# A change to a kernel

A Trainium2 kernel in raw Bass. Each change is traced through the code before it is run; then its result is given, and at the end why.

## The inputs

From the reference program:

~~~python
kernel_name = 'mk_adj_resnorm_d4_adj_r2_6e0825'
~~~

The reference program's inputs, by name, type and shape:

~~~text
x: float32 [8, 1024, 64]
adj: float32 [1024, 1024]
L0_gnn_H: float32 [1024, 64]
L0_gnn_W: float32 [64, 64]
L0_gnn_W_ind: float32 [64, 64]
L0_gnn_a_node: float32 [64]
L0_gnn_a_gn: float32 [64]
L0_gnn_a_ge: float32 [64]
L0_gnn_fcW: float32 [64, 128]
L0_gnn_fcb: float32 [128]
L0_gnn_av: float32 [128]
L1_gnn_Wh: float32 [8, 64, 128]
L1_gnn_bh: float32 [8, 128]
L1_gnn_W_out: float32 [1024, 64]
L1_gnn_b_out: float32 [64]
L2_gnn_intervention_value: float32 [1, 64]
L2_gnn_W1: float32 [64, 128]
L2_gnn_b1: float32 [64]
L2_gnn_W2: float32 [64, 64]
L2_gnn_b2: float32 [64]
L3_gnn_W: float32 [64, 64]
L3_gnn_a: float32 [128]
~~~

## The kernel

This version passes the check below. Parts that the changes do not touch are left out, as marked.

~~~python
from contextlib import ExitStack
import numpy as np
import concourse.bass as bass
from concourse import mybir
F32 = mybir.dt.float32
F16 = mybir.dt.float16
BF16 = mybir.dt.bfloat16
I32 = mybir.dt.int32
ACT = mybir.ActivationFunctionType
ALU = mybir.AluOpType
AX = mybir.AxisListType
P = 128
B, N, D = 8, 1024, 64
NT = N // P
HEADS, HID = 8, 128
E = 64
HALF = 512
NEG = -1.0e30
LOWEST = -3.0e38
SPLIT = 4096.0
# ... lines 21 to 23 left out
FREE = 1
# ... lines 25 to 27 left out
    def sb(self, name, shape, dt=F32):
        return self.ctx.enter_context(self.nc.sbuf_tensor(self.tag + name, shape, dt))
    def ps(self, name, shape, dt=F32):
        return self.ctx.enter_context(self.nc.psum_tensor(self.tag + name, shape, dt))
    def sem(self, name):
        if not self.sems:
            self.ctx.callback(self.clear)
        self.sems.append(self.nc.alloc_semaphore(self.tag + name))
        return self.sems[-1]
# ... lines 37 to 39 left out
def cols(i, width=P):
    return slice(i * width, (i + 1) * width)
def apart(eng, c):
    eng.sem_inc(c["passed"], 1)
# ... lines 44 to 63 left out
            def _(sp):
                for dst, src in pairs:
                    sp.dma_start(dst, src).then_inc(loaded, 16)
                sp.wait_ge(loaded, 16 * len(pairs))
def layer_norm(nc, X, tag, pairs=(), out=None):
# ... lines 69 to 77 left out
        S = {k: m.sem("ln_" + k + tag) for k in ("sum", "mean", "centred", "centred_pool", "squared", "square_sum",
                                                 "var", "std", "rstd", "done", "done_pool", "stored")}
# ... lines 80 to 86 left out
        DVE, POOL = slice(0, GD), slice(GD, G)
# ... lines 88 to 170 left out
        ones = m.sb("ones0", [P, P])
# ... lines 172 to 193 left out
        def each_lane(eng, steps, ahead=()):
# ... lines 195 to 209 left out
        S = {k: m.sem("l0_" + k) for k in (
            "projected", "projected_n", "projected_c", "projected_g", "ht_copied", "slope", "lrelu", "h_copied", "masked", "nmax", "alpha_exp", "alpha_inv", "alpha", "alphaT_ps",
            "alphaT", "agg_ps", "agg", "agg_exp", "agg_relu", "he", "edge_ps", "q", "Tse", "beta_t", "beta32",
            "beta_hi", "beta", "se_ps", "c_lg", "c_max", "c_sub", "c_exp", "c_sum", "c_inv", "c_ready",
            "cT_ps", "batch")}
# ... lines 215 to 465 left out
                    dve.tensor_scalar(out=st["neg"][:, t, :], in0=adj[:, t % 2, :], scalar1=0.0, scalar2=NEG,
                                      op0=ALU.is_equal, op1=ALU.mult).then_inc(deg_part, 1)
# ... lines 468 to 504 left out
def l0_edges(nc, st, gT, y):
    J = E // 2
    RING = 4
# ... lines 508 to 517 left out
        psA = m.ps("psA", [D, N])
        sel = m.sem("sel_step")
        c_loaded = [m.sem(f"edge_c_loaded{k}") for k in range(RING)]
        S = {k: m.sem("edge_" + k) for k in ("beta", "v", "relu", "exp", "elu", "y", "summed", "g")}
# ... lines 522 to 678 left out
        S = {k: m.sem("comb_" + k) for k in ("ind", "g", "tr", "indT", "fc1", "fc2", "tanh1", "tanh2", "t", "diff", "w", "w1",
                                             "gN", "d", "d2", "d3", "x")}
# ... lines 681 to 688 left out
            def _(sp):
                sp.dma_start(X[:, :, :, :], w["x"]).then_inc(x_loaded, 16)
# ... lines 691 to 772 left out
def layer0(nc, w, c, X):
    with ExitStack() as ctx:
# ... lines 775 to 787 left out
        st["crows"] = nc.dram_tensor("coef_rows", [B * E, N], F32).ap()
# ... lines 789 to 802 left out
        S = {k: m.sem("l1p_" + k) for k in ("x_hi", "x_lo", "m_ps", "m_abs", "m_max", "pow2", "inv", "scale", "ms",
                                            "m_hi", "m_lo", "mask", "xt_ps", "xt_act", "xt_dve")}
# ... lines 805 to 825 left out
                dve.tensor_copy(tab[:, :, BIAS], bh[:, :]).then_inc(S["scale"], 1)
# ... lines 827 to 847 left out
            def _(pool):
                pool.memset(st["H2"][:, :, :, :], 0.0).then_inc(S["mask"], 1)
                pool.wait_ge(S["m_abs"], 2)
                pool.partition_all_reduce(top[:, 1, :], top[:, 0, :], P, bass.bass_isa.ReduceOp.max)\
                    .then_inc(S["m_max"], 1)
# ... lines 853 to 867 left out
            def _(act):
                act.wait_ge(S["m_ps"], 1)
                act.activation(Ms[:, :, :], psM[:, :, :], ACT.Abs).then_inc(S["m_abs"], 1)
                for b in range(B):
                    act.wait_ge(S["xt_ps"], b + 1)
                    act.activation(st["XT1"][D:P, b, :], psX[b % 2][0:D, :], ACT.Copy).then_inc(S["xt_act"], 1)
                    act.activation(st["XT1"][0:D, b, :], psX[b % 2][0:D, :], ACT.Copy).then_inc(S["xt_act"], 1)
def l1_heads(nc, c, st):
    U = B * HEADS
    RING = 4
    with ExitStack() as ctx:
        m = Mem(nc, ctx)
        XT1, XT2, XP, M12, H2, tab = (st[k] for k in ("XT1", "XT2", "XP", "M12", "H2", "tab"))
        neg = c["neg"]
# ... lines 882 to 885 left out
        Z = m.sb("Z1", [P, RING, N])
        Hn = m.sb("Hn1", [P, RING, N], F16)
        Ln = m.sb("Ln1", [P, RING, N], F16)
        mx = m.sb("mx1", [P, RING])
        nb = m.sb("nb1", [P, RING])
        rs = [m.sb(f"rs{q}", [P, NT]) for q in range(2)]
        rinv = m.sb("rinv", [P, 4])
# ... lines 893 to 896 left out
        OT = m.sb("OT", [P, HALF])
        yb = m.sb("yb", [P, HALF])
        yr = m.sb("yr", [P, HALF])
        psS = [m.ps(f"psS{i}", [P, N]) for i in range(2)]
        psA = m.ps("psAtt", [P, HALF])
# ... lines 902 to 905 left out
        S = {k: m.sem("l1_" + k) for k in (
            "scales", "weights", "g_ps", "g_hi", "g_lo", "gt_ps", "gt", "scores", "masked", "bias", "exps", "hi", "lo",
            "o_ps", "rinv32", "rinv_hi", "rinv", "r_ps", "r_copied", "o_scaled", "y_ps", "y_biased", "y", "h2_ps", "h2")}
# ... lines 909 to 914 left out
        def phases(eng, unit):
            unit(0, 0, first=True)
            unit(1, 1, second=True)
            with eng.Fori(1, U // 2 - 1) as i:
                unit(2 * i, 0)
                unit(2 * i + 1, 1)
            unit(U - 2, 0)
            unit(U - 1, 1, last=True)
        with nc.Block() as block:
# ... lines 924 to 937 left out
                def unit(u, q, first=False, second=False, last=False):
                    for t in range(NT):
                        turn(u, t, first)
# ... lines 941 to 958 left out
                def unit(u, q, first=False, second=False, last=False):
                    for t in range(NT):
                        low(u, t, first)
                        if t == 2 and not last:
                            stage_scales(u + 1, 1 - q, first)
                        if t == 3:
                            stage_weights(u, q, first or second)
# ... lines 966 to 993 left out
                def attend(u, half, j0):
                    b, _ = bh(u)
                    for j in range(j0, j0 + 4):
                        pe.matmul(psA[:, :], XP[:, j, b, :], EH[half][:, j, :], start=(j == 0), stop=False)
                        last = pe.matmul(psA[:, :], XP[:, j, b, :], EL[half][:, j, :], start=False, stop=(j == NT - 1))
                    if j0:
                        last.then_inc(S["o_ps"], 1)
# ... lines 1001 to 1070 left out
            def _(act):
                def exps(u, q, t):
                    r = t % RING
                    act.wait_ge(S["bias"], NT * u + t + 1)
                    act.activation(Z[:, r, :], Z[:, r, :], ACT.Exp, bias=nb[:, r:r + 1], scale=TS[q][:, 0:1],
                                   accum_out=rs[q][:, t:t + 1]).then_inc(S["exps"], 1)
# ... lines 1077 to 1083 left out
                def g_high(u):
                    act.wait_ge(S["g_ps"], u + 1)
                    act.activation(gg[:, :, 0:D], psG[:, :].rearrange("p (t f) -> p t f", f=D), ACT.Copy,
                                   scale=1.0 / SPLIT).then_inc(S["g_hi"], 1)
# ... lines 1088 to 1100 left out
                def unit(u, q, first=False, second=False, last=False):
                    for t in range(NT):
                        new = ahead(u, q, t, last)
# ... lines 1104 to 1117 left out
            def _(dve):
                def mask(u, q, t, early=False):
# ... lines 1120 to 1124 left out
                    dve.tensor_tensor_reduce(out=Z[:, r, :], in0=psS[t % 2][:, :], in1=neg[:, t, :], scale=1.0,
                                             scalar=LOWEST, op0=ALU.add, op1=ALU.max,
                                             accum_out=mx[:, r:r + 1]).then_inc(S["masked"], 1)
                def bias(u, q, t):
                    r = t % RING
                    if t == 0:
                        dve.wait_ge(S["scales"], u + 1)
                    dve.wait_ge(S["masked"], NT * u + t + 1)
                    dve.tensor_scalar(out=nb[:, r:r + 1], in0=mx[:, r:r + 1], scalar1=TS[q][:, 1:2], scalar2=LN_PEAK,
                                      op0=ALU.mult, op1=ALU.add).then_inc(S["bias"], 1)
# ... lines 1135 to 1159 left out
                def scale(i, early=False):
# ... lines 1161 to 1194 left out
                def unit(u, q, first=False, second=False, last=False):
                    for t in range(NT):
                        new = ahead(u, q, t, last)
# ... lines 1198 to 1218 left out
def l1_output(nc, c, X, H2, bout):
    with ExitStack() as ctx:
        m = Mem(nc, ctx, "out_")
        neg, ident = c["neg"], c["ident"]
        Z = m.sb("Z", [P, 4, N])
# ... lines 1224 to 1230 left out
            def _(act):
                h = H2[:, :, :, :].rearrange("p (k t) b f -> p k (t b f)", k=4)
                for k in range(4):
                    act.activation(Z[:, k, :], h[:, k, :], ACT.Abs).then_inc(absd, 1)
            @block.gpsimd
            def _(pool):
                pool.wait_ge(part_max, 5)
                pool.partition_all_reduce(top[:, 1:2], top[:, 0:1], P, bass.bass_isa.ReduceOp.max).then_inc(all_max, 1)
# ... lines 1239 to 1268 left out
        mx = m.sb("mx", [P, 4])
        nb = m.sb("nb", [P, 4])
        rs = [m.sb(f"rs{q}", [P, NT]) for q in range(2)]
        rinv = m.sb("rinv", [P, 4])
        EH = [m.sb(f"EH{k}", [P, NT, HALF], F16) for k in range(2)]
        EL = [m.sb(f"EL{k}", [P, NT, HALF], F16) for k in range(2)]
        OT = m.sb("OT", [P, HALF])
        o1, o2, o3 = (m.sb(k, [P, 4, D]) for k in ("o1", "o2", "o3"))
        psS = [m.ps(f"psS{i}", [P, N]) for i in range(2)]
        psE = [m.ps(f"psE{i}", [P, HALF]) for i in range(2)]
        psA = m.ps("psA", [P, HALF])
        psB = m.ps("psB", [P, HALF])
        psB16 = psB[:, :].bitcast(F16)
        S = {k: m.sem(k) for k in (
            "h_hi", "h_lo", "xt_ps", "xt", "xg", "scores", "masked", "bias", "exps", "transposed", "hi", "lo",
            "o_ps", "ot", "on_ps", "rinv", "o1", "o2", "o3", "x")}
        def phases(eng, unit):
            unit(0, 0, first=True)
            with eng.Fori(0, B // 2 - 1) as i:
                unit(2 * i + 1, 1)
                unit(2 * i + 2, 0)
            unit(B - 1, 1, last=True)
        with nc.Block() as block:
# ... lines 1292 to 1297 left out
                def unit(b, q, first=False, last=False):
                    if not first:
                        add_x(2 * b - 2, b - 1, 0)
                        add_x(2 * b - 1, b - 1, 1)
# ... lines 1302 to 1306 left out
            def _(pe):
                def turn(b, q):
                    pe.wait_ge(S["h_lo"], b + 1)
                    for t in range(NT):
                        last = pe.transpose(psB16[:, cols(t)], HP[q][:, t, :], c["ident16"][:, :])
                    last.then_inc(S["xt_ps"], 1)
# ... lines 1313 to 1318 left out
                def attend(q, half, j0):
                    for j in range(j0, j0 + 4):
                        pe.matmul(psA[:, :], HP[q][:, j, :], EH[half][:, j, :], start=(j == 0), stop=False)
                        last = pe.matmul(psA[:, :], HP[q][:, j, :], EL[half][:, j, :], start=False, stop=(j == NT - 1))
                    if j0:
                        last.then_inc(S["o_ps"], 1)
# ... lines 1325 to 1329 left out
                def unit(b, q, first=False, last=False):
                    for t in range(NT):
# ... lines 1332 to 1341 left out
                        for k in range(2):
                            if not (first and t == 0):
                                pe.wait_ge(S["lo"], 2 * g - 1 + k)
                            for j in range(4):
                                end = pe.transpose(psE[k][:, cols(j)], Z[:, t % 4, cols(4 * k + j)], ident[:, :])
# ... lines 1347 to 1386 left out
            def _(act):
# ... lines 1388 to 1390 left out
                def exps(b, q, t):
                    act.wait_ge(S["bias"], NT * b + t + 1)
                    act.activation(Z[:, t % 4, :], Z[:, t % 4, :], ACT.Exp, bias=nb[:, t % 4:t % 4 + 1],
                                   scale=sc[:, 2:3], accum_out=rs[q][:, t:t + 1]).then_inc(S["exps"], 1)
# ... lines 1395 to 1426 left out
            def _(dve):
# ... lines 1428 to 1440 left out
                def mask(b, q, t):
                    g = NT * b + t
                    dve.wait_ge(S["scores"], g + 1)
                    apart(dve, c)
                    dve.tensor_tensor_reduce(out=Z[:, t % 4, :], in0=psS[t % 2][:, :], in1=neg[:, t, :], scale=1.0,
                                             scalar=LOWEST, op0=ALU.add, op1=ALU.max,
                                             accum_out=mx[:, t % 4:t % 4 + 1]).then_inc(S["masked"], 1)
                def bias(b, t):
                    dve.wait_ge(S["masked"], NT * b + t + 1)
                    dve.tensor_scalar(out=nb[:, t % 4:t % 4 + 1], in0=mx[:, t % 4:t % 4 + 1], scalar1=sc[:, 3:4],
                                      scalar2=LN_PEAK, op0=ALU.mult, op1=ALU.add).then_inc(S["bias"], 1)
                def low(b, t, between=None):
                    g = NT * b + t
                    half = t // 4
                    for k in range(2):
# ... lines 1456 to 1458 left out
                        dve.tensor_tensor(out=EL[half][:, 4 * k:4 * k + 4, cols(t % 4)],
                                          in0=psE[k][:, :].rearrange("p (j n) -> p j n", n=P),
                                          in1=EH[half][:, 4 * k:4 * k + 4, cols(t % 4)],
                                          op=ALU.subtract).then_inc(S["lo"], 1)
                def normalise(i, q, half):
                    dve.wait_ge(S["exps"], 4 * i + 4)
                    dve.reciprocal(rinv[:, :], rs[q][:, 4 * half:4 * half + 4]).then_inc(S["rinv"], 1)
                    dve.wait_ge(S["rinv"], i + 1)
                    dve.wait_ge(S["on_ps"], i + 1)
                    dve.tensor_tensor(out=o1[:, :, :], in0=psB[:, 0:4 * D].rearrange("p (t f) -> p t f", f=D),
                                      in1=rinv[:, :].unsqueeze(2).broadcast_to([P, 4, D]), op=ALU.mult)\
                        .then_inc(S["o1"], 1)
                def finish(i):
                    dve.wait_ge(S["o1"], i + 1)
                    dve.tensor_tensor(out=o2[:, :, :], in0=o1[:, :, :],
                                      in1=bout[:, :].unsqueeze(1).broadcast_to([P, 4, D]), op=ALU.add)\
                        .then_inc(S["o2"], 1)
                    dve.wait_ge(S["o2"], i + 1)
                    dve.wait_ge(S["x"], i + FREE)
                    apart(dve, c)
                    dve.scalar_tensor_tensor(out=o3[:, :, :], in0=o2[:, :, :], scalar=0.01, in1=o2[:, :, :],
                                             op0=ALU.mult, op1=ALU.max).then_inc(S["o3"], 1)
                def unit(b, q, first=False, last=False):
                    for t in range(NT):
                        new = (b, q, t + 2) if t < NT - 2 else None if last else (b + 1, 1 - q, t - NT + 2)
# ... lines 1484 to 1541 left out
def layer2(nc, w, c, X):
    STEPS, PAIRS = 3, B // 2
    with ExitStack() as ctx:
# ... lines 1545 to 1552 left out
        psE, psH, psT, psN = (m.ps(k, [P, N]) for k in ("psE2", "psH2", "psT2", "psN2"))
        zeroed, copied, started = m.sem("l2_zeroed"), m.sem("l2_copied"), m.sem("l2_started")
        S = {k: m.sem("l2_" + k) for k in ("vt0_ps", "vt0", "eff_ps", "eff", "h_ps", "h", "v_ps", "vt", "v")}
        with nc.Block() as block:
            @block.gpsimd
            def _(pool):
                for n, k in enumerate((W1a, W1b, W2)):
                    pool.memset(k[0:D, D:P], 0.0).then_inc(zeroed, 1)
                    pool.wait_ge(zeroed, 2 * n + 1)
                    pool.memset(k[D:P, 0:D], 0.0).then_inc(zeroed, 1)
                    pool.wait_ge(zeroed, 2 * n + 2)
            @block.vector
            def _(dve):
                dve.sem_inc(S["v"], FREE)
                for p in range(PAIRS):
                    pair = slice(2 * p, 2 * p + 2)
                    dve.tensor_copy(V[:, :, pair, :], X[:, :, pair, :]).then_inc(copied, 1)
                    dve.wait_ge(copied, p + 1)
                    dve.tensor_copy(V[0:1, 0, pair, :], o["iv"][:, pair, :]).then_inc(started, 1)
                for p in range(PAIRS):
                    dve.wait_ge(S["vt0_ps"], p + 1)
                    dve.tensor_copy(VT[:, p, :], (psE, psH, psT, psN)[p][:, :]).then_inc(S["vt0"], 1)
                with dve.Fori(0, STEPS) as s:
                    for p in range(PAIRS):
                        i = PAIRS * s + p
                        dve.wait_ge(S["v_ps"], i + 1 + FREE)
                        dve.tensor_scalar(out=VT[:, p, :], in0=psT[:, :], scalar1=b2[:, 0:1], scalar2=None, op0=ALU.add)\
                            .then_inc(S["vt"], 1)
                        dve.tensor_tensor(out=V[:, :, 2 * p:2 * p + 2, :].rearrange("p t b f -> p t (b f)"),
                                          in0=psN[:, :].rearrange("p (t c) -> p t c", c=P),
                                          in1=b2r[:, :, :].rearrange("p b f -> p (b f)").unsqueeze(1)
                                          .broadcast_to([P, NT, P]), op=ALU.add).then_inc(S["v"], 1)
                dve.wait_ge(S["v"], STEPS * PAIRS + FREE)
                dve.tensor_tensor(out=X[:, :, :, :].rearrange("p t b f -> p (t b f)"),
                                  in0=X[:, :, :, :].rearrange("p t b f -> p (t b f)"),
                                  in1=V[:, :, :, :].rearrange("p t b f -> p (t b f)"), op=ALU.add).then_inc(copied, 1)
            @block.tensor
            def _(pe):
                pe.sem_inc(S["v_ps"], FREE)
                for p in range(PAIRS):
                    pe.wait_ge(started, p + 1)
                    for t in range(NT):
                        last = pe.transpose((psE, psH, psT, psN)[p][:, cols(t)],
                                            V[:, t, 2 * p:2 * p + 2, :].rearrange("p b f -> p (b f)"), c["ident"][:, :])
# ... lines 1597 to 1599 left out
                def effects(s, p):
                    i = PAIRS * s + p
                    pe.wait_ge(S["eff"], i + FREE)
                    for j in range(NT):
                        for hf in range(2):
                            last = pe.matmul(psE[:, cols(hf, HALF)],
# ... lines 1606 to 1608 left out
                def update(s, p):
                    i = PAIRS * s + p
                    pe.wait_ge(S["eff"], i + 1 + FREE)
# ... lines 1612 to 1615 left out
                def output(s, p):
                    i = PAIRS * s + p
                    pe.wait_ge(S["h"], i + 1)
                    pe.wait_ge(S["v"], i + FREE)
                    for hf in range(2):
                        pe.matmul(psT[:, cols(hf, HALF)], W2[:, :], HT[:, cols(hf, HALF)], start=True, stop=True)
                    for t in range(NT):
                        last = pe.matmul(psN[:, cols(t)], HT[:, cols(t)], W2[:, :], start=True, stop=True)
                    last.then_inc(S["v_ps"], 1)
                with pe.Fori(0, STEPS) as s:
                    pe.wait_ge(S["v"], PAIRS * s + FREE)
                    effects(s, 0)
                    for p in range(PAIRS):
                        update(s, p)
                        if p + 1 < PAIRS:
                            effects(s, p + 1)
                        output(s, p)
            @block.scalar
            def _(act):
                act.sem_inc(S["eff"], FREE)
                with act.Fori(0, STEPS) as s:
                    for p in range(PAIRS):
                        i = PAIRS * s + p
                        act.wait_ge(S["eff_ps"], i + 1)
                        act.activation(EF[:, :], psE[:, :], ACT.Copy).then_inc(S["eff"], 1)
                        act.wait_ge(S["h_ps"], i + 1)
# ... lines 1642 to 1863 stand in the diff
                    dve.tensor_scalar(out=oe[:, :, :], in0=oe[:, :, :], scalar1=1.0, scalar2=-1.0, op0=ALU.min,
                                      op1=ALU.add).then_inc(S["o2"], 1)
                    dve.wait_ge(S["o2"], b + 1)
                    dve.wait_ge(S["x"], b + FREE)
# ... lines 1868 to 1911 stand in the diff
    return o, [(o[k][:, :], w[k]) for k in o]
def layer3(nc, w, c, X):
    with ExitStack() as ctx:
        m = Mem(nc, ctx)
        W3T, W3, a3 = (w["l3"][k] for k in ("W3T", "W3", "a3"))
        a3b = m.sb("a3b", [D, 2, P])
        A = [m.sb(f"A{k}", [D, P]) for k in range(2)]
        with ExitStack() as inner:
            mi = Mem(nc, inner)
            psA = mi.ps("psA3", [D, 2, P])
            ones, rep, a_ps, done = (mi.sem("l3_" + k) for k in ("ones", "rep", "a_ps", "a"))
            with nc.Block() as block:
                @block.vector
                def _(dve):
                    dve.memset(a3b[:, :, :], 1.0).then_inc(ones, 1)
                    dve.wait_ge(ones, 1)
                    for k in range(2):
                        dve.tensor_scalar(out=a3b[:, k, :], in0=a3b[:, k, :], scalar1=a3[:, k:k + 1], scalar2=None,
                                          op0=ALU.mult).then_inc(rep, 1)
                    dve.wait_ge(a_ps, 1)
                    for k in range(2):
                        dve.tensor_copy(A[k][:, :], psA[:, k, :]).then_inc(done, 1)
                @block.tensor
                def _(pe):
                    pe.wait_ge(rep, 2)
                    for k in range(2):
                        last = pe.matmul(psA[:, k, :], W3[:, :], a3b[:, k, :], start=True, stop=True)
                    last.then_inc(a_ps, 1)
        l3_attention(nc, c, X, W3T, A)
LAYERS = {0: layer0, 1: layer1, 2: layer2, 3: layer3}
WEIGHTS = {1: layer1_weights, 2: layer2_weights, 3: layer3_weights}
def build(nc, w, out, layers=(0, 1, 2, 3)):
    with ExitStack() as ctx:
        m = Mem(nc, ctx)
        X = m.sb("X", [P, NT, B, D])
        c = {"ident": m.sb("ident", [P, P]), "ident16": m.sb("ident16", [P, P], F16),
             "built": m.sem("ident_built"), "passed": m.sem("passed"),
             "neg": m.sb("neg", [P, NT, N], BF16)}
        make_constants(nc, c)
        w = dict(w)
        with ExitStack() as first:
            LAYERS[layers[0]](nc, w, c, X)
        for last, n in zip(layers, layers[1:]):
            with ExitStack() as own:
                w[f"l{n}"], pairs = WEIGHTS[n](Mem(nc, own), w)
                layer_norm(nc, X, f"_{last}", pairs)
                LAYERS[n](nc, w, c, X)
        layer_norm(nc, X, f"_{layers[-1]}", out=out)
def host_layout(v):
    x, adj, H = v["x"], v["adj"], v["L0_gnn_H"]
    tiles = lambda a: a.reshape(NT, P, *a.shape[1:])
    return {
# ... lines 1964 to 1980 left out
        "W3": v["L3_gnn_W"], "W3T": v["L3_gnn_W"].T, "a3": v["L3_gnn_a"].reshape(2, D).T,
# ... lines 1982 to 1996 left out
~~~

## The check

Each version is built for the chip and then run in the instruction-level simulator with its race detector on. The run must end, and the outputs must be finite and agree with the reference within bounds. A version can fail by a data race, a semaphore race, a deadlock, NaN or inf, wrong values, a read of memory that it has not written, or a refusal by the build. The simulator fills memory that was never written with NaN and refuses most reads of bytes that still belong to an earlier tile.

## Change 1, to the kernel above

~~~diff
--- before.py
+++ after.py
@@ -1642,222 +1642,286 @@
                         act.wait_ge(S["v_ps"], i + FREE)
                         act.activation(HT[:, :], psH[:, :], ACT.Relu, bias=b1[:, 0:1]).then_inc(S["h"], 1)
 def l3_attention(nc, c, X, W3T, A):
-    AHEAD = 3
+    AHEAD = 5
+    SLOPE = 0.2
+    R = D + 1
     with ExitStack() as ctx:
         m = Mem(nc, ctx, "add_")
         neg, ident = c["neg"], c["ident"]
         Xb = [m.sb(f"Xb{q}", [P, NT, D]) for q in range(2)]
         Tb = [m.sb(f"Tb{q}", [D, N]) for q in range(2)]
-        Hb = [m.sb(f"Hb{q}", [P, NT, D]) for q in range(2)]
-        Z = m.sb("Z2", [P, 4, N])
-        Z1 = m.sb("Z1s", [P, 2, N])
-        Z2 = m.sb("Z2s", [P, 2, N])
-        mx = m.sb("mx2", [P, 4])
+        Hb = [m.sb(f"Hb{q}", [P, NT, R]) for q in range(2)]
+        Z = m.sb("Z2", [P, NT, N])
+        up = m.sb("up2", [P, 2, N])
+        mx = m.sb("mx2", [P, NT])
         na = m.sb("na2", [P, 4])
-        nm = m.sb("nm2", [P, 4])
-        nb = m.sb("nb2", [P, 4, 2])
-        rs = [m.sb(f"rs2{q}", [P, NT]) for q in range(2)]
-        ri = m.sb("ri2", [P, NT])
-        e1 = [m.sb(f"e1{q}", [P, NT, 2]) for q in range(2)]
-        ET = m.sb("ET", [P, 2, NT, P])
+        nb = m.sb("nb2", [P, NT])
+        ri = m.sb("ri2", [P, 4])
+        e1 = [m.sb(f"e1{q}", [P, NT]) for q in range(2)]
+        ET = [m.sb(f"ET{h}", [P, NT, HALF]) for h in range(2)]
+        OT = m.sb("OT2", [R, HALF])
         o = m.sb("o2", [P, NT, D])
         oe = m.sb("o2e", [P, NT, D])
         o2 = m.sb("o2b", [P, NT, D])
         psS = [m.ps(f"psT{i}", [P, N]) for i in range(2)]
         psE = [m.ps(f"psU{i}", [P, HALF]) for i in range(2)]
-        psO = m.ps("psO", [P, NT, D])
+        psA = m.ps("psO", [R, HALF])
         psV = m.ps("psV", [P, HALF])
+        psN = psV[:, 0:4 * R].rearrange("p (t r) -> p t r", r=R)
         S = {k: m.sem("at_" + k) for k in (
-            "staged", "t_ps", "t", "v_ps", "v", "e1_ps", "e1", "e2_ps", "masked", "na", "nm", "bias", "exps",
-            "joined", "transposed", "ev0", "ev1", "o_ps", "rinv", "o1", "o2", "oexp", "o3", "x")}
+            "ones", "t_ps", "t", "v_ps", "v", "e1_ps", "e1", "e2_ps", "masked", "na", "bias", "relu",
+            "joined", "exps", "transposed", "ev0", "ev1", "o_ps", "ot", "on_ps", "rinv", "o1", "o2", "oexp", "o3", "x")}
+        staged = [m.sem(f"at_staged{q}") for q in range(2)]
         def phases(eng, unit):
             unit(0, 0, first=True)
-            with eng.Fori(0, B // 2 - 1) as i:
+            with eng.Fori(0, B // 2 - 2) as i:
                 unit(2 * i + 1, 1)
                 unit(2 * i + 2, 0)
-            unit(B - 1, 1, last=True)
+            unit(B - 3, 1)
+            unit(B - 2, 0, ending=True)
+            unit(B - 1, 1, ending=True, last=True)
+        def later(b, q, t, ahead, last=False):
+            t = t + ahead
+            return (b, q, t) if t < NT else None if last else (b + 1, 1 - q, t - NT)
         with nc.Block() as block:
+            @block.sync
+            def _(sp):
+                def stage(b, q):
+                    sp.dma_start(Xb[q][:, :, :], X[:, :, bass.ds(b, 1), :].squeeze(2)).then_inc(staged[q], 16)
+                def unit(b, q, first=False, ending=False, last=False):
+                    if not ending:
+                        sp.wait_ge(S["t_ps"], 2 * b + 2)
+                        apart(sp, c)
+                        stage(b + 2, q)
+                stage(0, 0)
+                stage(1, 1)
+                phases(sp, unit)
             @block.gpsimd
             def _(pool):
-                def stage(b, q):
-                    pool.tensor_copy(Xb[q][:, :, :], X[:, :, b, :]).then_inc(S["staged"], 1)
+                def join(b, q, t):
+                    g = NT * b + t
+                    pool.wait_ge(S["relu"], g + 1)
+                    pool.tensor_tensor(out=Z[:, t, :], in0=Z[:, t, :], in1=up[:, t % 2, :], op=ALU.add)\
+                        .then_inc(S["joined"], 1)
                 def add_x(b):
                     pool.wait_ge(S["o3"], b + 1)
                     pool.tensor_tensor(out=X[:, :, b, :], in0=X[:, :, b, :], in1=o2[:, :, :], op=ALU.add)\
                         .then_inc(S["x"], 1)
-                def unit(b, q, first=False, last=False):
-                    if not first:
-                        pool.wait_ge(S["t_ps"], 2 * b)
-                    if not last:
-                        stage(b + 1, 1 - q)
+                def unit(b, q, first=False, ending=False, last=False):
+                    for t in range(NT):
+                        tile = later(b, q, t, 2, last)
+                        if tile:
+                            join(*tile)
                     if not first:
                         add_x(b - 1)
                 pool.sem_inc(S["x"], FREE)
-                stage(0, 0)
+                for q in range(2):
+                    pool.memset(Hb[q][:, :, D:R], 1.0).then_inc(S["ones"], 1)
+                join(0, 0, 0)
+                join(0, 0, 1)
                 phases(pool, unit)
                 add_x(B - 1)
             @block.tensor
             def _(pe):
-                def prepare_x(b, q, half, first=False):
+                def prepare_x(b, q, half):
                     if half == 0:
-                        pe.wait_ge(S["staged"], b + 1)
-                    if not first or half:
-                        if half == 0:
-                            pe.wait_ge(S["e1"], 2 * b)
-                        else:
-                            pe.wait_ge(S["t"], 2 * b + half)
-                        apart(pe, c)
+                        pe.wait_ge(staged[q], 8 * (b - q) + 16)
+                    else:
+                        pe.wait_ge(S["t"], 2 * b + 1)
+                    apart(pe, c)
                     for t in range(4):
                         last = pe.transpose(psV[0:D, cols(t)], Xb[q][:, 4 * half + t, :], ident[:, :])
                     last.then_inc(S["t_ps"], 1)
-                def prepare_v(b, q):
+                def prepare_e(b, q):
                     pe.wait_ge(S["t"], 2 * b + 2)
-                    for t in range(NT):
-                        last = pe.matmul(psV[:, cols(t, D)], Tb[q][:, cols(t)], W3T[:, :], start=True, stop=True)
-                    last.then_inc(S["v_ps"], 1)
-                def prepare_e(b, q, early=False):
-                    if not early:
-                        pe.wait_ge(S["masked"], NT * (b - 1))
                     for hf in range(2):
                         last = pe.matmul(psS[q][:, cols(hf, HALF)], A[1][:, :], Tb[q][:, cols(hf, HALF)],
                                          start=True, stop=True)
                     last.then_inc(S["e2_ps"], 1)
-                    pe.wait_ge(S["v"], b + 1)
                     for t in range(NT):
                         last = pe.matmul(psV[:, t:t + 1], Tb[q][:, cols(t)], A[0][:, 0:1], start=True, stop=True)
                     last.then_inc(S["e1_ps"], 1)
-                def attend(b, q, t, early=False):
+                def prepare_v(b, q):
+                    for t in range(NT):
+                        last = pe.matmul(psV[:, cols(t, D)], Tb[q][:, cols(t)], W3T[:, :], start=True, stop=True)
+                    last.then_inc(S["v_ps"], 1)
+                def transpose(b, t, first=False):
                     g = NT * b + t
-                    pe.wait_ge(S["ev0"], g + 1)
-                    pe.wait_ge(S["ev1"], g + 1)
-                    if t == 0 and not early:
-                        pe.wait_ge(S["o1"], b)
-                    for j in range(NT):
-                        last = pe.matmul(psO[:, t, :], ET[:, t % 2, j, :], Hb[q][:, j, :],
-                                         start=(j == 0), stop=(j == NT - 1))
-                    last.then_inc(S["o_ps"], 1)
-                def unit(b, q, first=False, last=False):
-                    for t in range(NT):
-                        g = NT * b + t
+                    pe.wait_ge(S["exps"], g + 1)
+                    for k in range(2):
+                        if not (first and t == 0):
+                            pe.wait_ge(S[f"ev{k}"], g)
+                        for j in range(4):
+                            end = pe.transpose(psE[k][:, cols(j)], Z[:, t, cols(4 * k + j)], ident[:, :])
+                        end.then_inc(S["transposed"], 1)
+                def attend(b, q, half, quarter, early=False):
+                    if quarter == 0:
+                        if half:
+                            for k in range(2):
+                                pe.wait_ge(S[f"ev{k}"], NT * (b + 1))
+                        else:
+                            for k in range(2):
+                                pe.wait_ge(S[f"ev{k}"], NT * b + 4)
+                        if not early:
+                            pe.wait_ge(S["ot"], 2 * b + half)
+                    for j in (2 * quarter, 2 * quarter + 1):
+                        last = pe.matmul(psA[:, :], Hb[q][:, j, :], ET[half][:, j, :], start=(j == 0), stop=(j == NT - 1))
+                    if quarter == 3:
+                        last.then_inc(S["o_ps"], 1)
+                def turn(i):
+                    pe.wait_ge(S["ot"], i + 1)
+                    for t in range(4):
+                        last = pe.transpose(psN[:, t, :], OT[:, cols(t)], ident[0:R, 0:R])
+                    last.then_inc(S["on_ps"], 1)
+                def unit(b, q, first=False, ending=False, last=False):
+                    for t in range(NT):
+                        transpose(b, t, first)
+                        if t >= 4:
+                            attend(b, q, 0, t - 4, first)
+                        elif not first:
+                            attend(b - 1, 1 - q, 1, t)
                         if t == 0 and not first:
-                            attend(b - 1, 1 - q, NT - 1)
-                        pe.wait_ge(S["joined"], g + 1)
-                        for k in range(2):
-                            if not (first and t == 0):
-                                pe.wait_ge(S[f"ev{k}"], g)
-                            for j in range(4):
-                                end = pe.transpose(psE[k][:, cols(j)], Z[:, t % 4, cols(4 * k + j)], ident[:, :])
-                            end.then_inc(S["transposed"], 1)
-                        if t:
-                            attend(b, q, t - 1, first)
-                        if not last:
-                            if t in (1, 2):
-                                prepare_x(b + 1, 1 - q, t - 1)
+                            pe.wait_ge(S["o1"], 2 * b - 2)
+                            turn(2 * b - 2)
+                        if not ending:
+                            if t == 1:
+                                if not first:
+                                    pe.wait_ge(S["o1"], 2 * b - 1)
+                                else:
+                                    pe.wait_ge(S["v"], 1)
+                                prepare_x(b + 2, q, 0)
+                            if t == 2:
+                                prepare_x(b + 2, q, 1)
                             if t == 3:
-                                prepare_v(b + 1, 1 - q)
-                            if t == 4:
-                                prepare_e(b + 1, 1 - q, first)
-                prepare_x(0, 0, 0, True)
-                prepare_x(0, 0, 1, True)
+                                pe.wait_ge(S["masked"], NT * (b + 1))
+                                prepare_e(b + 2, q)
+                        if t == 5 and not last:
+                            if not ending:
+                                pe.wait_ge(S["e1"], b + 3)
+                            else:
+                                pe.wait_ge(S["o1"], 2 * b - 1)
+                            prepare_v(b + 1, 1 - q)
+                        if t == 6 and not first:
+                            if not last:
+                                pe.wait_ge(S["v"], b + 2)
+                            else:
+                                pe.wait_ge(S["o1"], 2 * b - 1)
+                            turn(2 * b - 1)
+                prepare_x(0, 0, 0)
+                prepare_x(0, 0, 1)
+                prepare_e(0, 0)
+                pe.wait_ge(S["e1"], 1)
+                prepare_x(1, 1, 0)
+                prepare_x(1, 1, 1)
+                prepare_e(1, 1)
+                pe.wait_ge(S["e1"], 2)
                 prepare_v(0, 0)
-                prepare_e(0, 0, True)
                 phases(pe, unit)
-                attend(B - 1, 1, NT - 1)
+                for t in range(4):
+                    attend(B - 1, 1, 1, t)
+                pe.wait_ge(S["o1"], 2 * B - 2)
+                turn(2 * B - 2)
+                pe.wait_ge(S["o1"], 2 * B - 1)
+                turn(2 * B - 1)
             @block.scalar
             def _(act):
-                def copy_t(b, q, half):
-                    act.wait_ge(S["t_ps"], 2 * b + half + 1)
-                    act.activation(Tb[q][:, cols(half, HALF)], psV[0:D, :], ACT.Copy).then_inc(S["t"], 1)
-                def copy_v(b, q):
+                def copy_v(b, q, early=False):
                     act.wait_ge(S["v_ps"], b + 1)
-                    act.activation(Hb[q][:, :, :], psV[:, :].rearrange("p (t f) -> p t f", f=D), ACT.Copy)\
+                    if not early:
+                        act.wait_ge(S["o_ps"], 2 * b - 2)
+                        apart(act, c)
+                    act.activation(Hb[q][:, :, 0:D], psV[:, :].rearrange("p (t f) -> p t f", f=D), ACT.Copy)\
                         .then_inc(S["v"], 1)
-                def exps(b, q, t, early=False):
+                def rise(b, q, t, early=False):
                     g = NT * b + t
-                    r = t % 4
-                    act.wait_ge(S["bias"], g + 1)
+                    act.wait_ge(S["masked"], g + 1)
                     if not early:
                         act.wait_ge(S["joined"], g - 1)
-                        apart(act, c)
-                    act.activation(Z1[:, t % 2, :], Z[:, r, :], ACT.Exp, bias=nb[:, r, 0:1])
-                    act.activation(Z2[:, t % 2, :], Z[:, r, :], ACT.Exp, bias=nb[:, r, 1:2], scale=0.2)\
-                        .then_inc(S["exps"], 1)
+                    act.activation(up[:, t % 2, :], Z[:, t, :], ACT.Relu, bias=e1[q][:, t:t + 1],
+                                   scale=(1.0 - SLOPE) / SLOPE).then_inc(S["relu"], 1)
+                def exps(b, q, t):
+                    act.wait_ge(S["bias"], 2 * b + t // 4 + 1)
+                    act.wait_ge(S["joined"], NT * b + t + 1)
+                    act.activation(Z[:, t, :], Z[:, t, :], ACT.Exp, bias=nb[:, t:t + 1]).then_inc(S["exps"], 1)
                 def exp_o(b):
-                    act.wait_ge(S["o1"], b + 1)
+                    act.wait_ge(S["o1"], 2 * b + 2)
                     act.activation(oe[:, :, :], o[:, :, :], ACT.Exp).then_inc(S["oexp"], 1)
-                def unit(b, q, first=False, last=False):
-                    for t in range(NT):
-                        g = NT * b + t
-                        ahead = t + AHEAD - 1
-                        if ahead < NT:
-                            exps(b, q, ahead)
-                        elif not last:
-                            exps(b + 1, 1 - q, ahead - NT)
-                        act.wait_ge(S["transposed"], 2 * g + 1)
-                        if not (first and t < 2):
-                            act.wait_ge(S["o_ps"], g - 1)
-                        act.activation(ET[:, t % 2, 0:4, :], psE[0][:, :].rearrange("p (j n) -> p j n", n=P), ACT.Copy)\
-                            .then_inc(S["ev0"], 1)
-                        if t in (1, 2) and not last:
-                            copy_t(b + 1, 1 - q, t - 1)
-                        if t == 3 and not last:
-                            copy_v(b + 1, 1 - q)
-                        if t == 1 and not first:
+                def evict(b, t, early=False):
+                    g, half = NT * b + t, t // 4
+                    act.wait_ge(S["transposed"], 2 * g + 1)
+                    if t % 4 == 0 and not early:
+                        act.wait_ge(S["o_ps"], 2 * b + half - 1)
+                    act.activation(ET[half][:, 0:4, cols(t % 4)], psE[0][:, :].rearrange("p (j n) -> p j n", n=P), ACT.Copy)\
+                        .then_inc(S["ev0"], 1)
+                def unit(b, q, first=False, ending=False, last=False):
+                    for t in range(NT):
+                        rising, tile = later(b, q, t, 3, last), later(b, q, t, 1, last)
+                        if tile:
+                            exps(*tile)
+                        if rising:
+                            rise(*rising)
+                        evict(b, t, first)
+                        if t == 5 and not last:
+                            copy_v(b + 1, 1 - q, first)
+                        if t == 7 and not first:
                             exp_o(b - 1)
-                copy_t(0, 0, 0)
-                copy_t(0, 0, 1)
-                copy_v(0, 0)
-                for t in range(AHEAD - 1):
-                    exps(0, 0, t, early=True)
+                act.wait_ge(S["ones"], 2)
+                copy_v(0, 0, True)
+                for t in range(2):
+                    rise(0, 0, t, early=True)
+                rise(0, 0, 2)
+                exps(0, 0, 0)
                 phases(act, unit)
                 exp_o(B - 1)
             @block.vector
             def _(dve):
+                def copy_t(b, q, half):
+                    dve.wait_ge(S["t_ps"], 2 * b + half + 1)
+                    dve.tensor_copy(Tb[q][:, cols(half, HALF)], psV[0:D, :]).then_inc(S["t"], 1)
+                def copy_o(i, early=False):
+                    dve.wait_ge(S["o_ps"], i + 1)
+                    if not early:
+                        dve.wait_ge(S["on_ps"], i)
+                    dve.tensor_copy(OT[:, :], psA[:, :]).then_inc(S["ot"], 1)
                 def copy_e1(b, q):
                     dve.wait_ge(S["e1_ps"], b + 1)
-                    dve.tensor_copy(e1[q][:, :, 0], psV[:, 0:NT]).then_inc(S["e1"], 1)
-                    dve.tensor_scalar(out=e1[q][:, :, 1], in0=psV[:, 0:NT], scalar1=0.2, scalar2=None, op0=ALU.mult)\
+                    dve.tensor_scalar(out=e1[q][:, :], in0=psV[:, 0:NT], scalar1=1.0 - SLOPE, scalar2=None, op0=ALU.mult)\
                         .then_inc(S["e1"], 1)
-                def mask(b, q, t):
+                def mask(b, q, t, early=False):
                     g = NT * b + t
-                    r = slice(t % 4, t % 4 + 1)
                     if t == 0:
                         dve.wait_ge(S["e2_ps"], b + 1)
+                    if not early:
+                        dve.wait_ge(S["transposed"], 2 * g - 14)
                     apart(dve, c)
-                    dve.tensor_tensor_reduce(out=Z[:, t % 4, :], in0=psS[q][:, :],
-                                             in1=neg[:, t, :], scale=1.0, scalar=LOWEST, op0=ALU.add, op1=ALU.max,
-                                             accum_out=mx[:, r]).then_inc(S["masked"], 1)
-                def bias_1(b, q, t):
-                    g = NT * b + t
-                    r = slice(t % 4, t % 4 + 1)
-                    dve.wait_ge(S["masked"], g + 1)
-                    if t == 0:
-                        dve.wait_ge(S["e1"], 2 * b + 2)
-                        apart(dve, c)
-                    dve.tensor_scalar(out=na[:, r], in0=mx[:, r], scalar1=e1[q][:, t, 0:1], scalar2=-1.0,
-                                      op0=ALU.add, op1=ALU.mult).then_inc(S["na"], 1)
-                def bias_2(b, q, t):
-                    r = slice(t % 4, t % 4 + 1)
-                    dve.wait_ge(S["na"], NT * b + t + 1)
-                    dve.scalar_tensor_tensor(out=nm[:, r], in0=na[:, r], scalar=0.2, in1=na[:, r],
-                                             op0=ALU.mult, op1=ALU.min).then_inc(S["nm"], 1)
-                def bias_3(b, q, t):
-                    dve.wait_ge(S["nm"], NT * b + t + 1)
-                    dve.tensor_scalar(out=nb[:, t % 4, :], in0=e1[q][:, t, :], scalar1=nm[:, t % 4:t % 4 + 1],
-                                      scalar2=None, op0=ALU.add).then_inc(S["bias"], 1)
-                def join(b, q, t):
-                    g = NT * b + t
-                    dve.wait_ge(S["exps"], g + 1)
-                    dve.scalar_tensor_tensor(out=Z[:, t % 4, :], in0=Z1[:, t % 2, :], scalar=1.0, in1=Z2[:, t % 2, :],
-                                             op0=ALU.mult, op1=ALU.max,
-                                             accum_out=rs[q][:, t:t + 1]).then_inc(S["joined"], 1)
-                def normalise(b, q):
-                    dve.wait_ge(S["joined"], NT * b + NT)
-                    dve.reciprocal(ri[:, :], rs[q][:, :]).then_inc(S["rinv"], 1)
-                    dve.wait_ge(S["rinv"], b + 1)
-                    dve.wait_ge(S["o_ps"], NT * b + NT)
-                    dve.tensor_tensor(out=o[:, :, :], in0=psO[:, :, :],
-                                      in1=ri[:, :].unsqueeze(2).broadcast_to([P, NT, D]), op=ALU.mult)\
+                    dve.tensor_tensor_reduce(out=Z[:, t, :], in0=psS[q][:, :],
+                                             in1=neg[:, t, :], scale=SLOPE, scalar=LOWEST, op0=ALU.add, op1=ALU.max,
+                                             accum_out=mx[:, t:t + 1]).then_inc(S["masked"], 1)
+                def bias(b, q, half, early=False):
+                    i, r = 2 * b + half, slice(4 * half, 4 * half + 4)
+                    dve.wait_ge(S["masked"], 4 * i + 4)
+                    dve.wait_ge(S["e1"], b + 1)
+                    if not early:
+                        dve.wait_ge(S["bias"], i)
+                    apart(dve, c)
+                    dve.scalar_tensor_tensor(out=na[:, :], in0=mx[:, r], scalar=-(1.0 - SLOPE) / SLOPE, in1=e1[q][:, r],
+                                             op0=ALU.mult, op1=ALU.subtract).then_inc(S["na"], 1)
+                    dve.wait_ge(S["na"], i + 1)
+                    dve.scalar_tensor_tensor(out=nb[:, r], in0=na[:, :], scalar=0.0, in1=mx[:, r],
+                                             op0=ALU.min, op1=ALU.subtract).then_inc(S["bias"], 1)
+                def evict(b, t, early=False):
+                    g, half = NT * b + t, t // 4
+                    dve.wait_ge(S["transposed"], 2 * g + 2)
+                    if t % 4 == 0 and not early:
+                        dve.wait_ge(S["o_ps"], 2 * b + half - 1)
+                    dve.tensor_copy(ET[half][:, 4:8, cols(t % 4)], psE[1][:, :].rearrange("p (j n) -> p j n", n=P))\
+                        .then_inc(S["ev1"], 1)
+                def normalise(i, half):
+                    dve.wait_ge(S["on_ps"], i + 1)
+                    dve.reciprocal(ri[:, :], psN[:, :, D]).then_inc(S["rinv"], 1)
+                    dve.wait_ge(S["rinv"], i + 1)
+                    dve.tensor_tensor(out=o[:, 4 * half:4 * half + 4, :], in0=psN[:, :, 0:D],
+                                      in1=ri[:, :].unsqueeze(2).broadcast_to([P, 4, D]), op=ALU.mult)\
                         .then_inc(S["o1"], 1)
                 def finish(b):
                     dve.wait_ge(S["oexp"], b + 1)
@@ -1868,44 +1932,44 @@
                     apart(dve, c)
                     dve.scalar_tensor_tensor(out=o2[:, :, :], in0=o[:, :, :], scalar=0.0, in1=oe[:, :, :],
                                              op0=ALU.max, op1=ALU.add).then_inc(S["o3"], 1)
-                def later(b, q, t, ahead, last=False):
-                    t = t + ahead
-                    return (b, q, t) if t < NT else None if last else (b + 1, 1 - q, t - NT)
-                def unit(b, q, first=False, last=False):
-                    for t in range(NT):
-                        g = NT * b + t
-                        new, before, joining = (later(b, q, t, k, last) for k in (AHEAD, AHEAD - 1, 1))
-                        if new:
-                            mask(*new)
-                        if before:
-                            bias_3(*before)
-                        if joining:
-                            join(*joining)
-                        if t == NT - AHEAD and not last:
-                            copy_e1(b + 1, 1 - q)
-                        if new:
-                            bias_1(*new)
+                def unit(b, q, first=False, ending=False, last=False):
+                    for t in range(NT):
                         if t == 0 and not first:
-                            normalise(b - 1, 1 - q)
-                        dve.wait_ge(S["transposed"], 2 * g + 2)
-                        if not (first and t < 2):
-                            dve.wait_ge(S["o_ps"], g - 1)
-                        dve.tensor_copy(ET[:, t % 2, 4:8, :], psE[1][:, :].rearrange("p (j n) -> p j n", n=P))\
-                            .then_inc(S["ev1"], 1)
-                        if new:
-                            bias_2(*new)
-                        if t == 2 and not first:
+                            copy_o(2 * b - 2)
+                        if t == 1 and not first:
+                            normalise(2 * b - 2, 0)
+                        if t == 4 and not first:
+                            copy_o(2 * b - 1)
+                        tile = later(b, q, t, AHEAD, last)
+                        if tile:
+                            mask(*tile, early=first and t < 3)
+                            if t in (2, 6):
+                                bias(tile[0], tile[1], tile[2] // 4)
+                        evict(b, t, first)
+                        if t in (1, 2) and not ending:
+                            copy_t(b + 2, q, t - 1)
+                        if t == 4 and not ending:
+                            dve.wait_ge(S["relu"], NT * (b + 1))
+                            copy_e1(b + 2, q)
+                        if t == 6 and not first:
+                            normalise(2 * b - 1, 1)
+                        if t == 7 and not first:
                             finish(b - 1)
+                copy_t(0, 0, 0)
+                copy_t(0, 0, 1)
                 copy_e1(0, 0)
+                copy_t(1, 1, 0)
+                copy_t(1, 1, 1)
+                copy_e1(1, 1)
                 for t in range(AHEAD):
-                    mask(0, 0, t)
-                    bias_1(0, 0, t)
-                    bias_2(0, 0, t)
-                    if t < AHEAD - 1:
-                        bias_3(0, 0, t)
-                join(0, 0, 0)
+                    mask(0, 0, t, early=True)
+                    if t == 3:
+                        bias(0, 0, 0, early=True)
                 phases(dve, unit)
-                normalise(B - 1, 1)
+                copy_o(2 * B - 2)
+                normalise(2 * B - 2, 0)
+                copy_o(2 * B - 1)
+                normalise(2 * B - 1, 1)
                 finish(B - 1)
 def layer3_weights(m, w):
     o = {"W3T": m.sb("W3T", [D, D]), "W3": m.sb("W3", [D, D]), "a3": m.sb("a3", [D, 2])}
~~~

### Trace

1. Hunks in order.
- Constants and buffers: `AHEAD` 5; `Z` has 8 slots; `Z1`/`Z2` become `up` (2 slots); `Hb` has 65 columns; `ET` has two halves; `OT` is new; `psO` becomes [65,512]; `psN` is a view of `psV`; `staged` is two DMA semaphores.
- `phases`: the loop shrinks to 2 trips, then units 5, 6 and 7.
- Sync: DMA of `X` into `Xb`. Pool: memset of ones, `join`, `add_x`.
- PE: prepare two units ahead, attend by halves, `turn`.
- ACT: `rise`, `exps`, `evict`, `copy_v`. DVE: `copy_t`, `copy_o`, `mask`, `bias`, `normalise`.

2. Space and loops. PSUM: `psS` 2×4 KiB, `psE` 2×2 KiB, `psA` 2 KiB and `psV` 2 KiB make 16 KiB, exactly 8 banks. `psN` ends at column 260 of 512. In SBUF, `Z` 32 KiB, `ET` 32 KiB, `up` 8 KiB, X 16 KiB, `neg` 16 KiB and the small buffers are near 130 KiB, far below the limit. `Fori(0, 2)` gives units 1..4, then 5, 6, 7. Units 6 and 7 are `ending`, so staging stops at b+2 = 7.

3. Arithmetic. `mask` leaves Z = 0.2·e2 + neg; whether `scale` also multiplies neg hardly matters, since −2e29 still masks. `rise` gives relu(4Z + 0.8·e1) = relu(0.8(e1+e2)). The sum is lrelu(e1+e2) − 0.2·e1, and the row-constant term cancels in the softmax. `na` = −4·mx − 0.8·e1 and `nb` = min(na,0) − mx, which is minus the row maximum of that sum. The largest exponent is 0 and the sum is at least about 1. The ones column yields the sum in row 64, and `turn` puts it at `psN[:, :, D]`. The values are right and finite.

4. Staging. Do the thresholds match? `8 * (b - q) + 16` gives 16 for b=0 and b=1, 32 for b=2 and b=3, 64 for b=6 and b=7: four DMAs per semaphore. `sp.wait_ge(S["t_ps"], 2 * b + 2)` holds the next DMA on that semaphore until PE has read the earlier landing, so two never share it in flight. The Trainium skill's DMA page says only the full 16 means landed; each wait asks for full multiples. `add_x(b)` writes X[b] far downstream of its staged read; other b are disjoint bytes.

5. `psV` is the most shared bank. In the prologue, `prepare_x(0)` half 1 waits `t`≥1, `prepare_e` waits `t`≥2, `prepare_x(1,1,0)` follows `e1`≥1, and `prepare_v(0)` follows `e1`≥2. In unit b:
- t=0, `turn(2b-2)`: waits `o1`≥2b−2, the reads of `turn(2b-3)`.
- t=1, `prepare_x(b+2)`: waits `o1`≥2b−1, or `v`≥1 in unit 0.
- t=5, `prepare_v`: waits `e1`≥b+3, or when ending `o1`≥2b−1.
- t=6, `turn(2b-1)`: waits `v`≥b+2, or in the last unit `o1`≥2b−1.

6. Unit 0 skips the turn at t=6, so is `copy_v(1)` still reading `psV` when unit 1 runs `turn(0)` behind `o1`≥0? Before it PE runs `transpose(1,0)`, waiting `ev0`≥8. ACT's `evict(0,7)` comes after `copy_v(1)` at t=5 on a queue the skill calls strict FIFO, so the eighth `ev0` increment follows that read. The same chain covers `attend(1,1,0,..)` reading `Hb[1]`: it waits `ev0`≥12. The ones columns are covered by `act.wait_ge(S["ones"], 2)` ahead of every ACT increment.

7. Z slots. `mask` at g reuses the slot of g−8; transposes through g−8 count 2(g−8)+2 = 2g−14, the wait written. `early=first and t < 3` covers g=5,6,7; g=8 waits for 2. `rise` overwrites `up[t%2]` after `joined`≥g−1, that is join g−2. `exps` waits `joined`≥g+1. Pool's `join` waits `relu`, after ACT's read of Z and transitively after `mask`.

8. `nb` and `na`. Could `bias(b+1, 0)` overwrite `nb[:, 0:4]` under ACT? It stands at unit b, t=6, after `mask(b+1,3)` waited `transposed`≥16b+8; tiles 0..3 of b have been exponentiated. For half 1 at t=2, `mask(b,7)` waited ≥16b, all of b−1. `bias` indices run 0, 1, 2 and so on; `masked`≥4i+4 asks 4, 8, 12, all issued earlier. `na` reuse waits `bias`≥i.

9. `e1`, `Tb` and `psS`. `copy_e1(b+2,q)` waits `relu`≥8(b+1), the last `rise` of b; DVE's own last read, bias(b,1), is at t=2. `Tb[q]` for b+2 is written after `prepare_v(b)` of unit b−1, through `t_ps`. `prepare_e` overwrites `psS[q]` after `masked`≥8(b+1); the last such mask is at DVE t=2. PE reaches that wait at t=3, so no cycle.

10. Attention and eviction. Attend i writes `psA` after `ot`≥i; `copy_o(i)` writes `OT` after `on_ps`≥i; `evict` writes `ET[half]` after `o_ps`≥2b+half−1, exactly the previous use of that half. `copy_v(b+1)` waits `o_ps`≥2b, both attends of b−1. At t=4, PE's `attend(b,0,0)` waits `ot`≥2b, given by `copy_o(2b-1)` at the start of DVE t=4, which needs `o_ps`≥2b from PE t=3. The `psA` group is alone in its bank, so no transpose clears its bits.

11. Deadlock around t=4..7. DVE t=4 waits on rise(b,7) in ACT t=4, which needs join(b,5); that join needs rise(b,5) at ACT t=2. ACT t=7 needs bias(b+1,0) from DVE t=6, mask(b+1,2) from DVE t=5 and join(b+1,0). `finish(b-1)` at DVE t=7 needs `exp_o(b-1)`, which needs `o1`≥2b from DVE t=6. Pool's `add_x(b-1)` follows its join(b+1,1), which needs only ACT t=6. Everything points backward.

12. Tail. Unit 7: `turn(12)` after `o1`≥12, `turn(13)` after `o1`≥13. Then attends of half 1 wait `ot`≥15 from the trailing `copy_o(14)`, whose `on_ps`≥14 is met; `turn(14)` waits `o1`≥14 and `turn(15)` waits 15. `exp_o(7)` waits 16. Counts end right.

13. Operator legality. The Pool operands are all SBUF. Each DVE instruction has at most one PSUM tensor, and `ri` is SBUF. `ident[0:R, 0:R]` fits K=65, with output [128,65]. `bass.ds(b, 1)` with `.squeeze(2)` in a loop-indexed DMA is a builder form the Trainium skill does not describe; nothing printed refuses it.

14. Same-engine reads after writes: `masked`, `na`, `rinv` and `e1` are awaited, and `finish` sees `o` through `oexp`. `o` is rewritten at unit b+1 t=1, after `finish(b-1)`, which itself waited for ACT's read.

15. Weighing: no fault found. The riskiest access is `turn(0)` overwriting `psV` after `copy_v(1)`, closed by `pe.wait_ge(S[f"ev{k}"], g)` with g=8 in `transpose`. The remaining doubt is the dynamic DMA form and the builder. The forecast is a pass.

Verdict before the run: it passes the check (chance of passing: 79 in 100).

### Result

The version passed the check. It also gave the right result on a Trainium2 chip.

## Why change 1 passed

A near version failed with a data race:

~~~text
RaceCondition: Single-core race (core 0)
WRITE(add_o2b) without proper synchronization with prior op READ(add_o2b) which is Pool instruction #1039, but this WRITE is only synchronized with Pool instructions through #1038.
Prior Instruction I-9181 :  PL TensorTensor wait:S[add_at_o3]>=7 out=[dt.float32@X_set+384:[[4096, 128], [512, 8], [1, 64]]] in=[dt.float32@X_set+384:[[4096, 128], [512, 8], [1, 64]], dt.float32@add_o2b_set:[[512, 128], [1, 512]]] op=AluOpType.add 
[cut]
~~~

From that version to this one:

~~~diff
--- before.py
+++ after.py
@@ -1671,5 +1671,5 @@
         S = {k: m.sem("at_" + k) for k in (
             "ones", "t_ps", "t", "v_ps", "v", "e1_ps", "e1", "e2_ps", "masked", "na", "bias", "relu",
-            "joined", "exps", "transposed", "ev0", "ev1", "o_ps", "ot", "on_ps", "rinv", "o1", "o2", "oexp", "o3")}
+            "joined", "exps", "transposed", "ev0", "ev1", "o_ps", "ot", "on_ps", "rinv", "o1", "o2", "oexp", "o3", "x")}
         staged = [m.sem(f"at_staged{q}") for q in range(2)]
         def phases(eng, unit):
@@ -1706,5 +1706,6 @@
                 def add_x(b):
                     pool.wait_ge(S["o3"], b + 1)
-                    pool.tensor_tensor(out=X[:, :, b, :], in0=X[:, :, b, :], in1=o2[:, :, :], op=ALU.add)
+                    pool.tensor_tensor(out=X[:, :, b, :], in0=X[:, :, b, :], in1=o2[:, :, :], op=ALU.add)\
+                        .then_inc(S["x"], 1)
                 def unit(b, q, first=False, ending=False, last=False):
                     for t in range(NT):
@@ -1714,4 +1715,5 @@
                     if not first:
                         add_x(b - 1)
+                pool.sem_inc(S["x"], FREE)
                 for q in range(2):
                     pool.memset(Hb[q][:, :, D:R], 1.0).then_inc(S["ones"], 1)
@@ -1927,4 +1929,5 @@
                                       op1=ALU.add).then_inc(S["o2"], 1)
                     dve.wait_ge(S["o2"], b + 1)
+                    dve.wait_ge(S["x"], b + FREE)
                     apart(dve, c)
                     dve.scalar_tensor_tensor(out=o2[:, :, :], in0=o[:, :, :], scalar=0.0, in1=oe[:, :, :],
~~~

The easiest break is the single buffer `o2`: DVE rewrites it in each `finish(b)` while Pool reads it in `add_x(b-1)`. What keeps it right is `dve.wait_ge(S["x"], b + FREE)`, fed by `pool.sem_inc(S["x"], FREE)` and the `.then_inc(S["x"], 1)` on `add_x`.

With `FREE = 1`, `finish(7)` waits for 8, which is 1 plus the seven increments of `add_x(0)` to `add_x(6)`.

The near version lacks exactly those three parts and the entry for `x` in the semaphore list. Its message names the prior read: Pool `TensorTensor`, `wait:S[add_at_o3]>=7`, at `X_set+384`. 384 = 6·64, so this is `add_x(6)`. The write is likely the last instruction of `finish(7)`; the message does not print it.

The code explains why the last unit is exposed. After `add_x(b-1)` with b up to 6, Pool still runs joins of unit b+1, whose results return to DVE through `exps`, `transposed` and the waits of `mask` and `evict`. In unit 7 the last join comes before `add_x(6)`, so DVE's chain ends one Pool instruction short: through #1038, likely `join(7, 1, 7)`, against #1039.

The rule comes from the message: a write must be ordered after the earlier read. The kernel before the change also carries the `x` guard. This version also gave the right result on the chip.

The trace in hindsight. The outcome was right, but the reasons miss the decisive buffer. Step 14 treats `o`, and step 11 places `add_x(b-1)` after `join(b+1,1)` only to look for a cycle; no step asks whether `finish(b)` may overwrite `o2` under Pool's read, or counts `S["x"]`. Step 15 instead picks `turn(0)` over `psV` as the riskiest access. That chain recounts correctly: `ev0` at 8 includes `evict(0,7)`, which follows `copy_v(1)`. The result settles the doubt left in step 13 about the `bass.ds(b, 1)` DMA with `.squeeze(2)`: it builds and runs. No step rested on left-out lines.

To carry over. When work is reordered on an engine that also reads a single reused buffer, count the semaphore that releases this buffer through the last unit, because later instructions that order the reuse elsewhere may be absent there.
